# A change to a kernel

A Trainium2 kernel in raw Bass. Each change is traced through the code before it is run; then its result is given, and at the end why.

## The kernel

This version passes the check below. Parts that the changes do not touch are left out, as marked.

~~~python
from contextlib import ExitStack
import math
import concourse.bass as bass
from concourse import mybir
ALU = mybir.AluOpType
ACT = mybir.ActivationFunctionType
AX = mybir.AxisListType
F32 = mybir.dt.float32
BF16 = mybir.dt.bfloat16
I32 = mybir.dt.int32
U8 = mybir.dt.uint8
U16 = mybir.dt.uint16
F32R = mybir.dt.float32r
P = 128
EPS = 1e-5
def flamingo_kernel(nc, x, ctx_in, mask, g_xattn, g_ffn, wq, wk, wv, wo, bo, wg, bg, w1, b1, w2, b2, out):
    B, N, D = x.shape
    S = ctx_in.shape[1]
    INNER = wq.shape[1]
    DH = 64
    H = INNER // DH
    E, _, I = w1.shape
    SCALE = DH ** -0.5
    BIG = 3.3e38
    DC = D // P
    IC = I // P
    QT = N // P
    TT = B * QT
    T = B * N
    CK = 256
    KT = CK // P
    NC = S // CK
# ... lines 33 to 37 left out
    NT = TT + E
    RW = D + 4
    MEAN, VAR, RSTD, TOKEN = D, D + 1, D + 2, D + 3
    NOWHERE = 1 << 30
    sorted_rows = nc.dram_tensor("sorted_rows", [NT * P, RW], F32, kind="Internal").ap()
    with ExitStack() as stack:
        def sb(name, shape, dt=F32):
            return stack.enter_context(nc.sbuf_tensor(name, shape, dt))
# ... lines 46 to 53 left out
        bg_sb = sb("bg_sb", [P, E])
# ... lines 55 to 58 left out
        x_sb = rows[:, :, 0:D]
        mask_sb = sb("mask_sb", [P, TT, S], U8)
        ident = sb("ident", [P, P])
        ident_bf = sb("ident_bf", [P, P], BF16)
        ones = sb("ones", [P, P])
# ... lines 64 to 70 stand in the diff
        eps = sb("eps", [P, 1])
        xnT = sb("xnT", [P, DC, T])
        q_hi = sb("q_hi", [P, M, N], F32R)
        q_lo = sb("q_lo", [P, M, N], F32R)
        rowmin = sb("rowmin", [P, TT, NC])
        fullrow = sb("fullrow", [P, TT])
# ... lines 77 to 83 stand in the diff
        v_sb = sb("v_sb", [P, KT, INNER])
        maskneg = sb("maskneg", [P, QT, CK], BF16)
# ... lines 86 to 110 left out
        def over_probs(shape, dt=F32):
            size = math.prod(shape[1:])
            part = routing[0:shape[0], routed[0]:routed[0] + size]
            routed[0] += size
            if dt != F32:
                part = part.bitcast(dt)
            if len(shape) == 2:
                return part
            return part.rearrange("p (a b) -> p a b", a=shape[1]) if len(shape) == 3 else part
        logits = over_probs([P, TT, E])
        lmax = over_probs([P, TT])
        first_w = sb("first_w", [P, E])
        ismax = over_probs([P, TT, E])
        onehot = over_probs([P, TT, E])
        earlier = over_probs([P, TT, E])
        count = over_probs([P, E])
        fills = over_probs([P, E, TT])
        tiles = over_probs([P, E])
        tile_sum = over_probs([P, E, E])
        tile_off = over_probs([P, E])
        place0 = over_probs([P, E])
# ... lines 132 to 142 stand in the diff
        sxT, h_pre, h_sb, hT = (ffn[:, i] for i in range(4))
        s_bank = [stack.enter_context(nc.psum_tensor(f"s_bank{i}", [P, 2, 512], F32)) for i in range(2)]
        one_bank = [stack.enter_context(nc.psum_tensor(f"bank{i}", [P, 512], F32)) for i in range(4)]
        bank = [s_bank[0][:, 0], s_bank[0][:, 1], s_bank[1][:, 0], s_bank[1][:, 1]] + [b[:] for b in one_bank]
        s_x = [sem(f"s_x{b}") for b in range(B)]
        s_wq = sem("s_wq")
        s_mask = [sem(f"s_mask{b}") for b in range(B)]
# ... lines 150 to 154 left out
        route_const = sem("route_const")
# ... lines 156 to 158 left out
        dve_step = sem("dve_step")
# ... lines 160 to 164 left out
        visit_ready = sem("visit_ready")
# ... lines 166 to 198 left out
        zeroed = sem("zeroed")
# ... lines 200 to 203 left out
        xt2_sb = sem("xt2_sb")
        logit_ps = sem("logit_ps")
        count_ready = sem("count_ready")
        rank_ps = sem("rank_ps")
        place_ready = sem("place_ready")
        table_ready = sem("table_ready")
# ... lines 210 to 215 left out
        empty_ready = sem("empty_ready")
        sxn_ready = sem("sxn_ready")
        sxT_ps = sem("sxT_ps")
        sxT_ready = sem("sxT_ready")
# ... lines 220 to 228 left out
        def chunk_dst(u):
# ... lines 230 to 232 left out
            half = INNER // 512
# ... lines 234 to 240 left out
        def _(sp):
# ... lines 242 to 248 left out
            sp.dma_start(wq_sb[:], wq.rearrange("(c p) n -> p c n", p=P)).then_inc(s_wq, 16)
            load_mask(0)
            for b in range(1, B):
                load_x(b)
                load_mask(b)
            sp.dma_start(wk_sb, wk.rearrange("(c p) n -> p c n", p=P)).then_inc(s_wkv, 16)
# ... lines 255 to 270 stand in the diff
                    sp.dma_start(wo_sb[:], wo.rearrange("(m p) d -> p m d", p=P)).then_inc(s_wo, 16)
                    sp.wait_ge(empty_ready, 2)
                    sp.dma_start(sorted_rows.rearrange("(t p) r -> p t r", p=P),
                                 empty_row[:].unsqueeze(1).broadcast_to([P, NT, RW])).then_inc(s_empty, 16)
            sp.wait_ge(x2_ready, QT)
            sp.dma_start(b2_sb, b2.unsqueeze(0).broadcast_to([P, E, D])).then_inc(s_b2, 16)
            n = sp.snap(done)
            sp.wait_ge(proj_ps, n * UNITS + 1)
            sp.dma_start(w1_sb, w1.rearrange("e (c p) i -> p e c i", p=P)).then_inc(s_w1, 16)
            sp.wait_ge(attn_done, B)
            sp.dma_start(b1_sb, b1.unsqueeze(0).broadcast_to([P, E, I])).then_inc(s_b1, 16)
            sp.dma_start(w2_sb, w2.rearrange("e (c p) d -> p e c d", p=P)).then_inc(s_w2, 16)
            sp.wait_ge(s_sorted, 16 * TT)
            sp.dma_start(srow[:, 0:2, :], sorted_rows[0:2 * P, :].rearrange("(t p) r -> p t r", p=P))\
                .then_inc(s_rows, 16)
            with sp.Fori(1, NT // 2) as i:
                sp.wait_ge(s_rows, i * 16)
# ... lines 288 to 290 left out
            sp.wait_ge(s_rows, 16 * (NT // 2))
        @block.gpsimd
        def _(pool):
            nc.gpsimd.memset(ident[:], 0.0).then_inc(pool_step, 1)
            nc.gpsimd.memset(ident_bf[:], 0.0).then_inc(pool_step, 1)
            nc.gpsimd.memset(eps[:], EPS).then_inc(ident_ready, 1)
            nc.gpsimd.memset(ones[:], 1.0).then_inc(ident_ready, 1)
            for e in range(E):
                nc.gpsimd.memset(first_w[:, e:e + 1], float(E - e)).then_inc(ident_ready, 1)
            pool.wait_ge(pool_step, 2)
# ... lines 301 to 315 stand in the diff
            nc.gpsimd.memset(before[:], 1.0).then_inc(pool_step, 1)
            pool.wait_ge(pool_step, 3)
# ... lines 318 to 323 stand in the diff
            pool.wait_ge(pool_step, 4)
            nc.gpsimd.tensor_tensor(x_sb, x_sb, bo_sb[:].unsqueeze(1).broadcast_to([P, TT, D]),
                                    ALU.add).then_inc(xb_ready, 1)
            pool.wait_ge(s_b2, 16)
            nc.gpsimd.tensor_scalar(b2_sb, b2_sb, gate[:, 1:2], None, ALU.mult).then_inc(b2_ready, 1)
            pool.wait_ge(s_empty, 16)
            pool.wait_ge(place_ready, 1)
            for tt in range(TT):
                nc.gpsimd.indirect_dma_start(out=sorted_rows, in_=rows[:, tt, :], in_offset=None,
                                             out_offset=bass.IndirectOffsetOnAxis(ap=place[:, tt:tt + 1], axis=0))\
                    .then_inc(s_sorted, 16)
            out_rows = out.rearrange("b n d -> (b n) d")
# ... lines 336 to 344 stand in the diff
                                                     out_offset=bass.IndirectOffsetOnAxis(
                                                         ap=srow[:, s, TOKEN:RW].bitcast(I32), axis=0),
                                                     bounds_check=T - 1, oob_is_err=False).then_inc(s_out, 16)
                    pool.reg_add(written, written, 32)
                with pool.Else():
                    pool.nop()
            pool.wait_ge(s_out, pool.snap(written))
        @block.scalar
        def _(act):
            act.dma_start(gate_in[:, 0:1], g_xattn.unsqueeze(0).broadcast_to([P, 1])).then_inc(s_small, 16)
            act.dma_start(gate_in[:, 1:2], g_ffn.unsqueeze(0).broadcast_to([P, 1])).then_inc(s_small, 16)
            act.dma_start(bo_sb[:], bo.unsqueeze(0).broadcast_to([P, D])).then_inc(s_small, 16)
            act.dma_start(bg_sb[:], bg.unsqueeze(0).broadcast_to([P, E])).then_inc(s_small, 16)
# ... lines 358 to 364 left out
            def std2(tt):
                act.wait_ge(var_ready, B + tt + 1)
                nc.scalar.activation(std[:, tt:tt + 1], rows[:, tt, VAR:VAR + 1], ACT.Sqrt,
                                     bias=eps[:]).then_inc(std_ready, 1)
            def take_xt2(tt):
                act.wait_ge(xt2_ps, tt + 1)
                nc.scalar.copy(xnT[:, :, tt * P:(tt + 1) * P],
                               bank[2 + tt % 2][:, 0:D].rearrange("p (c n) -> p c n", c=DC)).then_inc(xt2_sb, 1)
            std1(0)
            act.wait_ge(pro_ps, 1)
# ... lines 375 to 380 stand in the diff
            for b in range(B):
                for m in range(M):
                    act.wait_ge(q_ps, b * M + m + 1)
                    nc.scalar.copy(q_hi[:, m, :], bank[m % 4]).then_inc(q_hi_ready, 1)
# ... lines 385 to 389 left out
                if b == 0:
                    act.wait_ge(pro_ps, 3)
                    nc.scalar.copy(xnT[:, 0, N:T], bank[4]).then_inc(pro_act, 1)
                    act.wait_ge(zeroed, 2)
                else:
# ... lines 395 to 403 stand in the diff
                        act.wait_ge(proj_ps, units + 2)
                        nc.scalar.copy(chunk_dst(0), bank[0]).then_inc(proj_act, 1)
                        for u in range(1, 1 + M // 2):
                            act.wait_ge(proj_ps, units + (u + 2))
                            for dst, src in k_parts(k_hi, u):
                                last = nc.scalar.copy(dst, src)
                            last.then_inc(proj_act, 1)
                        for u in range(1 + M // 2, UNITS, 2):
                            act.wait_ge(proj_ps, units + (u + 2))
                            nc.scalar.copy(chunk_dst(u), bank[u % 4]).then_inc(proj_act, 1)
                        def take_pT(u):
                            act.wait_ge(ptrans_ready, g * 2 + (2 * u + 1))
                            act.wait_ge(o_ready, g + (max(u - 1, 0) + 1))
                            nc.scalar.copy(pT[:, u % 2, 0].rearrange("p t n -> p (t n)"), bank[4]).then_inc(pT_act, 1)
                        def take_rinv(u):
                            act.wait_ge(rinv_ps, g + (u + 1))
                            act.wait_ge(o_taken, g + (max(u - 1, 0) + 1))
                            nc.scalar.copy(rinv_b[:, u % 2, :], bank[7][:, 0:CK]).then_inc(rinv_taken, 1)
# ... lines 422 to 437 left out
                                take_rinv(u - 1)
# ... lines 439 to 444 stand in the diff
                            nc.scalar.activation(w_old[:], w_old[:], ACT.Exp)
                            nc.scalar.activation(w_new[:], w_new[:], ACT.Exp).then_inc(merge_exp, 1)
                            act.reg_add(merges, merges, 1)
# ... lines 448 to 454 left out
            for q in range(QT):
                std2(QT + q)
                if q >= 1:
# ... lines 458 to 469 stand in the diff
                    for s in range(2):
# ... lines 471 to 476 stand in the diff
        def _(dve):
# ... lines 478 to 480 left out
            def then(ins):
                steps[0] += 1
                ins.then_inc(dve_step, 1)
                dve.wait_ge(dve_step, steps[0])
# ... lines 485 to 491 left out
            def norm(a, z, dst, ready):
# ... lines 493 to 495 left out
                for t in range(a, z):
                    nc.vector.tensor_scalar(dst[:, t, :], x_sb[:, t, :], rows[:, t, MEAN:MEAN + 1],
                                            rows[:, t, RSTD:RSTD + 1], ALU.subtract, ALU.mult).then_inc(ready, 1)
# ... lines 499 to 502 left out
            def any_visible(b):
                tiles_b = slice(b * QT, (b + 1) * QT)
                dve.wait_ge(s_mask[b], 16)
                for t in range(b * QT, (b + 1) * QT, 2):
                    pairs = mask_sb[:, t:t + 2, :].rearrange("p t k -> p (t k)").bitcast(U16)
                    last = nc.vector.tensor_reduce(rowmin[:, t:t + 2, :].rearrange("p t c -> p (t c)"),
                                                   pairs.rearrange("p (n k) -> p n k", k=CK // 2), AX.X, ALU.min)
                then(last)
                then(nc.vector.tensor_scalar(rowmin[:, tiles_b], rowmin[:, tiles_b], 257.0, None, ALU.is_ge))
                nc.vector.tensor_reduce(chunkmin[:, b], rowmin[:, tiles_b].rearrange("p q c -> p c q"), AX.X, ALU.min)
                then(nc.vector.tensor_reduce(fullrow[:, tiles_b], rowmin[:, tiles_b], AX.X, ALU.min))
                then(nc.vector.tensor_reduce(fullb[:, b:b + 1], fullrow[:, tiles_b], AX.X, ALU.max))
# ... lines 515 to 523 stand in the diff
            dve.wait_ge(pro_ps, 2)
            nc.vector.tensor_copy(xnT[:, 1, 0:N], bank[5]).then_inc(pro_dve, 1)
# ... lines 526 to 540 left out
            dve.wait_ge(pro_ps, 4)
# ... lines 542 to 550 stand in the diff
                    nc.vector.scalar_tensor_tensor(x_sb[:, tt, :], bank[6 + tt % 2][:, 0:D], gate[:, 0:1], x_sb[:, tt, :],
                                                   ALU.mult, ALU.add).then_inc(x2_ready, 1)
# ... lines 553 to 558 stand in the diff
                else:
                    for m in range(M):
                        take_q(b, m)
                    dve.wait_ge(xb_ready, 1)
# ... lines 563 to 571 stand in the diff
                        g = n * PER
# ... lines 573 to 578 stand in the diff
                                last = nc.vector.tensor_tensor(dst, src, hi.bitcast(F32), ALU.subtract)
# ... lines 580 to 583 left out
                        def take_max(u):
                            m, j = u // 2, u % 2
                            dve.wait_ge(scores_ready, g + (u + 2))
                            nc.vector.tensor_reduce(cmax[:, u % 2], s_bank[u % 2][:].rearrange("p i (h k) -> p i h k", h=2),
                                                    AX.X, ALU.max).then_inc(cmax_done, 1)
                            dve.wait_ge(cmax_done, g + (u + 1))
                            nc.vector.tensor_scalar(negm[:, 2 * j:2 * j + 2, 2 * m:2 * m + 2], cmax[:, u % 2], -SCALE,
                                                    None, ALU.mult).then_inc(negm_ready, 1)
# ... lines 592 to 604 left out
                        def take_o(u):
# ... lines 606 to 609 left out
                            nc.vector.tensor_tensor(dst.rearrange("p s n -> p (s n)"), bank[6][:, 0:CK], rinv_b[:, u % 2, :],
                                                    ALU.mult).then_inc(o_taken, 1)
                        take_max(0)
                        for u in range(PER):
# ... lines 614 to 617 left out
                            if u >= 1:
# ... lines 619 to 624 stand in the diff
                            nc.vector.tensor_tensor(negm_new[:], negm_run[:], negm[:], ALU.min).then_inc(merge_step, 1)
# ... lines 626 to 631 left out
                            nc.vector.tensor_tensor(w_new[:], w_new[:], lsum[:], ALU.mult).then_inc(merge_step, 1)
                            dve.wait_ge(merge_step, ks + 2)
                            nc.vector.tensor_tensor(l_run[:], w_old[:], w_new[:], ALU.add).then_inc(merge_step, 1)
# ... lines 635 to 638 left out
                            nc.vector.tensor_tensor(w_new[:], w_new[:], l_inv[:], ALU.mult).then_inc(merge_step, 1)
# ... lines 640 to 664 left out
                        dve.reg_mov(later, 1)
                    with dve.Else():
# ... lines 667 to 689 stand in the diff
            then(nc.vector.tensor_reduce(tiles, fills, AX.X, ALU.add))
            then(nc.vector.tensor_tensor(tile_sum, tiles.unsqueeze(1).broadcast_to([P, E, E]), e_before[:],
                                         ALU.mult))
            then(nc.vector.tensor_reduce(tile_off, tile_sum, AX.X, ALU.add))
            then(nc.vector.scalar_tensor_tensor(place0, tile_off, float(P), bank[5][:, 0:E], ALU.mult, ALU.add))
            then(nc.vector.tensor_tensor(place_e, earlier, place0.unsqueeze(1).broadcast_to([P, TT, E]),
                                         ALU.add))
# ... lines 697 to 709 stand in the diff
                for s in range(2):
# ... lines 711 to 744 stand in the diff
            pe.sem_inc(scores_ready, 1)
# ... lines 746 to 755 left out
            def visit_sum(b):
                pe.wait_ge(visit_part, b + 1)
                nc.tensor.matmul(bank[6 + b][0:1, 0:NC], ones[:, 0:1], visit_p[:, b, :], start=True, stop=True)\
# ... lines 759 to 761 left out
            pe.wait_ge(pro_dve, 1)
# ... lines 763 to 768 stand in the diff
            def project_tile(tt):
                b, q = tt // QT, tt % QT
                if q >= 2:
                    pe.wait_ge(x2_ready, tt - 1)
# ... lines 773 to 782 left out
            def xn2_transposes(tt):
                pe.wait_ge(xn2_ready, tt + 1)
                if tt >= 2:
                    pe.wait_ge(xt2_sb, tt - 1)
                for c in range(DC):
                    last = nc.tensor.transpose(bank[2 + tt % 2][:, c * P:(c + 1) * P], xn2[:, tt, c * P:(c + 1) * P],
                                               ident[:])
                last.then_inc(xt2_ps, 1)
            def tile_logits(tt):
                pe.wait_ge(xt2_sb, tt + 1)
                for c in range(DC):
                    last = nc.tensor.matmul(bank[4][:, tt * E:(tt + 1) * E], xnT[:, c, tt * P:(tt + 1) * P],
                                            wg_sb[:, c, :], start=(c == 0), stop=(c == DC - 1))
                return last
            for b in range(B):
                for m in range(M):
                    if m >= 4:
                        pe.wait_ge(q_lo_ready, b * M + m - 3)
                    for c in range(DC):
# ... lines 802 to 814 left out
                    output_projection(b - 1)
# ... lines 816 to 824 stand in the diff
                        pe.wait_ge(s_ctx, n * 16 + 16)
                        for c in range(DC):
                            for t in range(KT):
                                last = nc.tensor.transpose(bank[0][:, c * CK + t * P:c * CK + (t + 1) * P],
                                                           ctx_sb[:, t, c * P:(c + 1) * P], ident[:])
                        last.then_inc(proj_ps, 1)
                        pe.wait_ge(proj_act, ua + 1)
                        for u in range(1, UNITS):
# ... lines 833 to 841 left out
                            else:
                                v = u - 1 - M // 2
                                t, half = v // (INNER // 512), v % (INNER // 512)
# ... lines 845 to 897 left out
                        for u in range(PER):
# ... lines 899 to 901 left out
                                values(u - 1)
# ... lines 903 to 908 stand in the diff
                                pe.wait_ge(merge_w, k * M + (m + 1))
# ... lines 910 to 923 left out
            for tt in range(QT):
                xn2_transposes(tt)
# ... lines 926 to 932 stand in the diff
                project_tile(QT + q)
                tile_logits(QT + q - 2)
                xn2_transposes(QT + q - 1)
            tile_logits(TT - 2)
            xn2_transposes(TT - 1)
            tile_logits(TT - 1).then_inc(logit_ps, 1)
            pe.wait_ge(route_const, 1)
            pe.wait_ge(count_ready, 1)
            nc.tensor.matmul(bank[5][:, 0:E], before[:], count, start=True, stop=True)
            nc.tensor.matmul(bank[5][:, E:2 * E], ones[:], count, start=True, stop=True).then_inc(rank_ps, 1)
# ... lines 943 to 959 stand in the diff
                            last = nc.tensor.matmul(bank[2 + s][:, 0:I], sxT[:, s, c * P:(c + 1) * P],
# ... lines 961 to 966 stand in the diff
                            last = nc.tensor.transpose(bank[4 + s][:, ic * P:(ic + 1) * P],
                                                       h_sb[:, s, ic * P:(ic + 1) * P], ident[:])
                        last.then_inc(hT_ps, 1)
                    for s in range(2):
                        pe.wait_ge(hT_ready, 2 * i + (s + 1))
                        pe.wait_ge(y_taken, 2 * i + (s + 1))
                        for ic in range(IC):
                            last = nc.tensor.matmul(bank[6 + s][:, 0:D], hT[:, s, ic * P:(ic + 1) * P],
# ... lines 975 to 982 stand in the diff
    import numpy as _np
# ... lines 984 to 992 left out
    shape = inputs['x'].shape
# ... lines 994 to 997 left out
~~~

## The check

Each version is built for the chip and then run in the instruction-level simulator with its race detector on. The run must end, and the outputs must be finite and agree with the reference within bounds. A version can fail by a data race, a semaphore race, a deadlock, NaN or inf, wrong values, a read of memory that it has not written, or a refusal by the build. The simulator fills memory that was never written with NaN and refuses most reads of bytes that still belong to an earlier tile.

## Change 1, to the kernel above

~~~diff
--- before.py
+++ after.py
@@ -64,7 +64,7 @@
         before = sb("before", [P, P])
         e_before = sb("e_before", [P, E, E])
         tile_start = sb("tile_start", [P, TT])
-        tile_no = sb("tile_no", [1, NT])
+        tile_no = sb("tile_no", [1, NT + 2])
         empty_row = sb("empty_row", [P, RW])
         stats = sb("stats", [P, TT, 6])
         std = sb("std", [P, TT])
@@ -77,7 +77,11 @@
         chunkmin = sb("chunkmin", [P, B, NC])
         fullb = sb("fullb", [P, B])
         visit_p = sb("visit_p", [P, B, NC])
-        visit = sb("visit", [1, B * NC], I32)
+        visited = sb("visited", [1, NC])
+        visit_cmp = sb("visit_cmp", [1, NC + 1, NC])
+        visit_cum = sb("visit_cum", [1, NC])
+        visit_no = sb("visit_no", [1, NC + 1])
+        visit = sb("visit", [1, B * (NC + 2)], I32)
         ctx_sb = sb("ctx_sb", [P, KT, D])
         k_hi = sb("k_hi", [P, M, 2, CK], F32R)
         k_lo = sb("k_lo", [P, M, 2, CK], F32R)
@@ -132,11 +136,13 @@
         place_e = over_probs([P, TT, E])
         place_f = over_probs([P, TT])
         place = over_probs([P, TT], I32)
-        tile_cmp = over_probs([1, NT, E - 1])
-        expert_f = over_probs([1, NT])
+        tile_cmp = over_probs([1, NT + 2, E - 1])
+        expert_f = over_probs([1, NT + 2])
         tiles_used = over_probs([1, 1])
-        tile_expert = over_probs([1, NT], I32)
-        pair_used = over_probs([1, NT // 2], I32)
+        tile_expert = over_probs([1, NT + 2], I32)
+        pair_used = over_probs([1, NT // 2])
+        pairs_f = over_probs([1, 1])
+        pairs = over_probs([1, 1], I32)
         srow = o_flat[:, E * D:E * D + NT * RW].rearrange("p (t r) -> p t r", r=RW)
         sxn = o_flat[:, E * D + NT * RW:E * D + NT * RW + 2 * D].rearrange("p (s d) -> p s d", d=D)
         ffn = pT[:].rearrange("p a h k n -> p (a h k n)").rearrange("p (b s n) -> p b s n", b=4, s=2)
@@ -255,16 +261,23 @@
             sp.dma_start(wv_sb, wv.rearrange("(c p) n -> p c n", p=P)).then_inc(s_wkv, 16)
             done = sp.alloc_register("sp_done")
             sp.reg_mov(done, 0)
+            left = sp.alloc_register("sp_left")
+            chunk = sp.alloc_register("sp_chunk")
             for b in range(B):
                 sp.wait_ge(visit_ready, b + 1)
-                with sp.Fori(0, NC) as c:
-                    flag = sp.value_load(visit[0:1, bass.ds(c + b * NC, 1)], min_val=0, max_val=1)
-                    with sp.If(flag > 0):
+                sp.reg_mov(left, sp.value_load(visit[0:1, b * (NC + 2):b * (NC + 2) + 1], min_val=1, max_val=NC))
+                sp.reg_mov(chunk, sp.value_load(visit[0:1, b * (NC + 2) + 1:b * (NC + 2) + 2], min_val=0, max_val=NC - 1))
+                with sp.Fori(0, NC) as i:
+                    with sp.If(sp.snap(left) > 0):
+                        c = sp.snap(chunk, min_val=0, max_val=NC - 1)
                         n = sp.snap(done)
                         sp.wait_ge(proj_ps, n * UNITS + 1)
                         sp.dma_start(ctx_sb[:], ctx_in[b, bass.ds(c * CK, CK), :]
                                      .rearrange("(t p) d -> p t d", p=P)).then_inc(s_ctx, 16)
+                        sp.reg_mov(chunk, sp.value_load(visit[0:1, bass.ds(i + (b * (NC + 2) + 2), 1)], min_val=0,
+                                                        max_val=NC - 1))
                         sp.reg_add(done, done, 1)
+                        sp.reg_add(left, left, -1)
                     with sp.Else():
                         sp.nop()
                 if b == 0:
@@ -301,15 +314,11 @@
             for m in (ident, ident_bf):
                 nc.gpsimd.affine_select(out=m[:], in_=m[:], compare_op=ALU.not_equal, fill=1.0, base=0,
                                         pattern=[[-1, P]], channel_multiplier=1).then_inc(ident_ready, 1)
-            for k in (k_hi, k_lo):
-                nc.gpsimd.memset(k[:].bitcast(F32), 0.0).then_inc(zeroed, 1)
-            nc.gpsimd.memset(empty_row[:, 0:TOKEN], 0.0).then_inc(empty_ready, 1)
-            nc.gpsimd.memset(empty_row[:, TOKEN:RW].bitcast(I32), NOWHERE).then_inc(empty_ready, 1)
             nc.gpsimd.iota(rows[:, :, TOKEN:RW].rearrange("p t o -> p (t o)").bitcast(I32), pattern=[[P, TT]], base=0,
                            channel_multiplier=1)
             nc.gpsimd.iota(tile_start[:], pattern=[[P, TT]], base=0, channel_multiplier=0,
                            allow_small_or_imprecise_dtypes=True)
-            nc.gpsimd.iota(tile_no[:], pattern=[[1, NT]], base=0, channel_multiplier=0,
+            nc.gpsimd.iota(tile_no[:], pattern=[[1, NT + 2]], base=0, channel_multiplier=0,
                            allow_small_or_imprecise_dtypes=True)
             nc.gpsimd.iota(e_before[:], pattern=[[-1, E], [1, E]], base=0, channel_multiplier=0,
                            allow_small_or_imprecise_dtypes=True)
@@ -318,6 +327,10 @@
             nc.gpsimd.tensor_scalar(e_before[:], e_before[:], 0.0, None, ALU.is_lt)
             nc.gpsimd.affine_select(out=before[:], in_=before[:], compare_op=ALU.is_gt, fill=0.0, base=0,
                                     pattern=[[1, P]], channel_multiplier=-1).then_inc(route_const, 1)
+            for k in (k_hi, k_lo):
+                nc.gpsimd.memset(k[:].bitcast(F32), 0.0).then_inc(zeroed, 1)
+            nc.gpsimd.memset(empty_row[:, 0:TOKEN], 0.0).then_inc(empty_ready, 1)
+            nc.gpsimd.memset(empty_row[:, TOKEN:RW].bitcast(I32), NOWHERE).then_inc(empty_ready, 1)
             pool.wait_ge(gate_ready, 1)
             pool.wait_ge(ln_ready, TT)
             nc.gpsimd.tensor_scalar(bo_sb[:], bo_sb[:], gate[:, 0:1], None, ALU.mult).then_inc(pool_step, 1)
@@ -336,9 +349,9 @@
             pool.wait_ge(table_ready, 1)
             written = pool.alloc_register("pool_written")
             pool.reg_mov(written, 0)
+            used = pool.value_load(pairs[0:1, 0:1], min_val=TT // 2, max_val=NT // 2)
             for i in range(NT // 2):
-                flag = pool.value_load(pair_used[0:1, i:i + 1], min_val=0, max_val=1)
-                with pool.If(flag > 0):
+                with pool.If(used > i):
                     for s in range(2 * i, 2 * i + 2):
                         pool.wait_ge(y_taken, s + 3)
                         nc.gpsimd.indirect_dma_start(out=out_rows, in_=srow[:, s, 0:D], in_offset=None,
@@ -375,6 +388,7 @@
             nc.scalar.copy(xnT[:, 0, 0:N], bank[4]).then_inc(pro_act, 1)
             done = act.alloc_register("act_done")
             act.reg_mov(done, 0)
+            left = act.alloc_register("act_left")
             merges = act.alloc_register("act_merges")
             act.reg_mov(merges, 0)
             later = act.alloc_register("act_later")
@@ -395,9 +409,9 @@
                     for q in range(QT):
                         std2(q)
                 act.wait_ge(visit_ready, b + 1)
-                with act.Fori(0, NC) as c:
-                    flag = act.value_load(visit[0:1, bass.ds(c + b * NC, 1)], min_val=0, max_val=1)
-                    with act.If(flag > 0):
+                act.reg_mov(left, act.value_load(visit[0:1, b * (NC + 2):b * (NC + 2) + 1], min_val=1, max_val=NC))
+                with act.Fori(0, NC) as i:
+                    with act.If(act.snap(left) > 0):
                         n = act.snap(done)
                         units = n * UNITS
                         g = n * PER
@@ -439,6 +453,7 @@
                         take_pT(PER - 1)
                         take_rinv(PER - 1)
                         act.reg_add(done, done, 1)
+                        act.reg_add(left, left, -1)
                         with act.If(act.snap(later) > 0):
                             k = act.snap(merges)
                             act.wait_ge(merge_arg, k + 1)
@@ -458,12 +473,9 @@
                     take_xt2(QT + q - 1)
             take_xt2(TT - 1)
             act.wait_ge(table_ready, 1)
+            act.reg_mov(left, act.value_load(pairs[0:1, 0:1], min_val=TT // 2, max_val=NT // 2))
             with act.Fori(0, NT // 2) as i:
-                flag = act.value_load(pair_used[0:1, bass.ds(i, 1)], min_val=0, max_val=1)
-                with act.If(flag > 0):
-                    for s in range(2):
-                        act.wait_ge(sxT_ps, 2 * i + (s + 1))
-                        nc.scalar.copy(sxT[:, s, :], bank[s][:, 0:D]).then_inc(sxT_ready, 1)
+                with act.If(act.snap(left) > 0):
                     for s in range(2):
                         act.wait_ge(h_pre_ready, 2 * i + (s + 1))
                         nc.scalar.activation(h_sb[:, s, :], h_pre[:, s, :], ACT.Gelu).then_inc(h_ready, 1)
@@ -471,6 +483,7 @@
                         act.wait_ge(hT_ps, 2 * i + (s + 1))
                         act.wait_ge(y_ps, 2 * i + (s + 1))
                         nc.scalar.copy(hT[:, s, :], bank[4 + s][:, 0:I]).then_inc(hT_ready, 1)
+                    act.reg_add(left, left, -1)
                 with act.Else():
                     act.nop()
         @block.vector
@@ -515,9 +528,20 @@
                 nc.vector.tensor_tensor(visit_p[:, b], fullb[:, b:b + 1].broadcast_to([P, NC]), chunkmin[:, b],
                                         ALU.subtract).then_inc(visit_part, 1)
             def to_visit(b):
+                dve.wait_ge(route_const, 1)
                 dve.wait_ge(visit_ps, b + 1)
-                nc.vector.tensor_scalar(visit[:, b * NC:(b + 1) * NC], bank[6 + b][0:1, 0:NC], -P + 0.5, None,
-                                        ALU.is_gt).then_inc(visit_ready, 1)
+                then(nc.vector.tensor_scalar(visited[:], bank[6 + b][0:1, 0:NC], -P + 0.5, None, ALU.is_gt))
+                then(nc.vector.tensor_tensor(visit_cmp[:, 0:NC, :], visited[:].unsqueeze(1).broadcast_to([1, NC, NC]),
+                                             e_before[0:1, 1:NC + 1, 0:NC], ALU.mult))
+                then(nc.vector.tensor_reduce(visit_cum[:], visit_cmp[:, 0:NC, :], AX.X, ALU.add))
+                then(nc.vector.tensor_tensor(visit_cmp[:, :, 0:NC - 1],
+                                             visit_cum[:, 0:NC - 1].unsqueeze(1).broadcast_to([1, NC + 1, NC - 1]),
+                                             tile_no[:, 0:NC + 1].unsqueeze(2).broadcast_to([1, NC + 1, NC - 1]),
+                                             ALU.is_le))
+                then(nc.vector.tensor_reduce(visit_no[:], visit_cmp[:, :, 0:NC - 1], AX.X, ALU.add))
+                at = b * (NC + 2)
+                nc.vector.tensor_copy(visit[:, at:at + 1], visit_cum[:, NC - 1:NC])
+                nc.vector.tensor_copy(visit[:, at + 1:at + NC + 2], visit_no[:]).then_inc(visit_ready, 1)
             dve.wait_ge(s_x[0], 16)
             variance(range(QT))
             norm(0, QT, xn, ln_ready)
@@ -542,9 +566,34 @@
             nc.vector.tensor_copy(xnT[:, 1, N:T], bank[5]).then_inc(pro_dve, 1)
             done = dve.alloc_register("dve_done")
             dve.reg_mov(done, 0)
+            left = dve.alloc_register("dve_left")
+            chunk = dve.alloc_register("dve_chunk")
             merges = dve.alloc_register("dve_merges")
             dve.reg_mov(merges, 0)
             later = dve.alloc_register("dve_later")
+            def route(b):
+                half = slice(b * QT, (b + 1) * QT)
+                shape = [P, QT, E]
+                dve.wait_ge(logit_ps, b + 1)
+                then(nc.vector.tensor_tensor(logits[:, half], bank[4][:, b * QT * E:(b + 1) * QT * E]
+                                             .rearrange("p (t e) -> p t e", e=E),
+                                             bg_sb[:].unsqueeze(1).broadcast_to(shape), ALU.add))
+                then(nc.vector.tensor_reduce(lmax[:, half], logits[:, half], AX.X, ALU.max))
+                then(nc.vector.tensor_tensor(ismax[:, half], logits[:, half],
+                                             lmax[:, half].unsqueeze(2).broadcast_to(shape), ALU.is_equal))
+                then(nc.vector.tensor_tensor(ismax[:, half], ismax[:, half],
+                                             first_w[:].unsqueeze(1).broadcast_to(shape), ALU.mult))
+                then(nc.vector.tensor_reduce(lmax[:, half], ismax[:, half], AX.X, ALU.max))
+                then(nc.vector.tensor_tensor(onehot[:, half], ismax[:, half],
+                                             lmax[:, half].unsqueeze(2).broadcast_to(shape), ALU.is_equal))
+                if b == 0:
+                    then(nc.vector.memset(earlier[:, 0, :], 0.0))
+                    for tt in range(1, QT + 1):
+                        then(nc.vector.tensor_tensor(earlier[:, tt, :], earlier[:, tt - 1, :], onehot[:, tt - 1, :],
+                                                     ALU.add))
+                else:
+                    nc.vector.tensor_reduce(count, onehot.rearrange("p t e -> p e t"), AX.X, ALU.add)\
+                        .then_inc(count_ready, 1)
             def after_attention(b):
                 for tt in range(b * QT, (b + 1) * QT):
                     dve.wait_ge(wo_ready, tt + 1)
@@ -553,6 +602,8 @@
                     dve.wait_ge(x2_ready, tt + 1)
                     variance([tt])
                     norm(tt, tt + 1, xn2, xn2_ready)
+                    if tt == QT + 1:
+                        route(0)
             for b in range(B):
                 if b == 0:
                     dve.wait_ge(zeroed, 2)
@@ -563,9 +614,11 @@
                     after_attention(b - 1)
                 dve.reg_mov(later, 0)
                 dve.wait_ge(visit_ready, b + 1)
-                with dve.Fori(0, NC) as c:
-                    flag = dve.value_load(visit[0:1, bass.ds(c + b * NC, 1)], min_val=0, max_val=1)
-                    with dve.If(flag > 0):
+                dve.reg_mov(left, dve.value_load(visit[0:1, b * (NC + 2):b * (NC + 2) + 1], min_val=1, max_val=NC))
+                dve.reg_mov(chunk, dve.value_load(visit[0:1, b * (NC + 2) + 1:b * (NC + 2) + 2], min_val=0, max_val=NC - 1))
+                with dve.Fori(0, NC) as i:
+                    with dve.If(dve.snap(left) > 0):
+                        c = dve.snap(chunk, min_val=0, max_val=NC - 1)
                         n = dve.snap(done)
                         slot = dve.snap(dve.snap(later, min_val=0, max_val=1) * (B - b) + b, min_val=0, max_val=B)
                         units = n * UNITS
@@ -573,6 +626,8 @@
                         dve.wait_ge(scores_ready, g + 1)
                         nc.vector.tensor_scalar(maskneg[:], mask_sb[:, b * QT:(b + 1) * QT, bass.ds(c * CK, CK)],
                                                 -BIG, None, ALU.mult).then_inc(mask_ready, 1)
+                        dve.reg_mov(chunk, dve.value_load(visit[0:1, bass.ds(i + (b * (NC + 2) + 2), 1)], min_val=0,
+                                                        max_val=NC - 1))
                         for u in range(1, 1 + M // 2):
                             dve.wait_ge(proj_act, n * UNITS_ACT + (u + 1))
                             for (dst, src), (hi, _) in zip(k_parts(k_lo, u), k_parts(k_hi, u)):
@@ -619,6 +674,7 @@
                                 take_o(u - 1)
                         take_o(PER - 1)
                         dve.reg_add(done, done, 1)
+                        dve.reg_add(left, left, -1)
                         with dve.If(dve.snap(later) > 0):
                             k = dve.snap(merges)
                             ks = k * 6
@@ -667,23 +723,9 @@
                         dve.nop()
                 nc.vector.memset(cmax[:], 0.0).then_inc(attn_done, 1)
             after_attention(B - 1)
-            dve.wait_ge(logit_ps, 1)
-            then(nc.vector.tensor_tensor(logits, bank[4][:, 0:TT * E].rearrange("p (t e) -> p t e", e=E),
-                                         bg_sb[:].unsqueeze(1).broadcast_to([P, TT, E]), ALU.add))
-            then(nc.vector.tensor_reduce(lmax, logits, AX.X, ALU.max))
-            then(nc.vector.tensor_tensor(ismax, logits, lmax.unsqueeze(2).broadcast_to([P, TT, E]),
-                                         ALU.is_equal))
-            then(nc.vector.tensor_tensor(ismax, ismax, first_w[:].unsqueeze(1).broadcast_to([P, TT, E]),
-                                         ALU.mult))
-            then(nc.vector.tensor_reduce(lmax, ismax, AX.X, ALU.max))
-            then(nc.vector.tensor_tensor(onehot, ismax, lmax.unsqueeze(2).broadcast_to([P, TT, E]),
-                                         ALU.is_equal))
-            nc.vector.tensor_reduce(count, onehot.rearrange("p t e -> p e t"), AX.X, ALU.add)\
-                .then_inc(count_ready, 1)
-            then(nc.vector.memset(earlier[:, 0, :], 0.0))
-            for tt in range(1, TT):
+            route(1)
+            for tt in range(QT + 1, TT):
                 then(nc.vector.tensor_tensor(earlier[:, tt, :], earlier[:, tt - 1, :], onehot[:, tt - 1, :], ALU.add))
-            dve.wait_ge(route_const, 1)
             dve.wait_ge(rank_ps, 1)
             then(nc.vector.tensor_tensor(fills, bank[5][:, E:2 * E].unsqueeze(2).broadcast_to([P, E, TT]),
                                          tile_start[:].unsqueeze(1).broadcast_to([P, E, TT]), ALU.is_gt))
@@ -697,13 +739,15 @@
             then(nc.vector.tensor_tensor(place_e, place_e, onehot, ALU.mult))
             then(nc.vector.tensor_reduce(place_f, place_e, AX.X, ALU.add))
             nc.vector.tensor_copy(place, place_f).then_inc(place_ready, 1)
-            then(nc.vector.tensor_tensor(tile_cmp, tile_off[0:1, 1:E].unsqueeze(1).broadcast_to([1, NT, E - 1]),
-                                         tile_no[:].unsqueeze(2).broadcast_to([1, NT, E - 1]), ALU.is_le))
+            then(nc.vector.tensor_tensor(tile_cmp, tile_off[0:1, 1:E].unsqueeze(1).broadcast_to([1, NT + 2, E - 1]),
+                                         tile_no[:].unsqueeze(2).broadcast_to([1, NT + 2, E - 1]), ALU.is_le))
             nc.vector.tensor_reduce(expert_f, tile_cmp, AX.X, ALU.add)
             then(nc.vector.tensor_tensor(tiles_used, tile_off[0:1, E - 1:E], tiles[0:1, E - 1:E], ALU.add))
             nc.vector.tensor_copy(tile_expert, expert_f)
-            nc.vector.tensor_tensor(pair_used, tile_no[:].rearrange("p (i s) -> p i s", s=2)[:, :, 0],
-                                    tiles_used.broadcast_to([1, NT // 2]), ALU.is_lt).then_inc(table_ready, 1)
+            then(nc.vector.tensor_tensor(pair_used, tile_no[:, 0:NT].rearrange("p (i s) -> p i s", s=2)[:, :, 0],
+                                         tiles_used.broadcast_to([1, NT // 2]), ALU.is_lt))
+            then(nc.vector.tensor_reduce(pairs_f, pair_used, AX.X, ALU.add))
+            nc.vector.tensor_copy(pairs, pairs_f).then_inc(table_ready, 1)
             dve.wait_ge(table_ready, 1)
             def norm_pair(i):
                 dve.wait_ge(s_rows, i * 16 + 16)
@@ -711,34 +755,50 @@
                     row = srow[:, bass.ds(2 * i + s, 1), :].rearrange("p t r -> p (t r)")
                     nc.vector.tensor_scalar(sxn[:, s, :], row[:, 0:D], row[:, MEAN:MEAN + 1], row[:, RSTD:RSTD + 1],
                                             ALU.subtract, ALU.mult).then_inc(sxn_ready, 1)
-            def finish_pair(i, more):
-                flag = dve.value_load(pair_used[0:1, bass.ds(i, 1)], min_val=0, max_val=1)
-                with dve.If(flag > 0):
-                    experts = [dve.value_load(tile_expert[0:1, bass.ds(2 * i + s, 1)], min_val=0, max_val=E - 1)
-                               for s in range(2)]
+            def take_sxT(i):
+                for s in range(2):
+                    dve.wait_ge(sxT_ps, 2 * i + (s + 1))
+                    nc.vector.tensor_copy(sxT[:, s, :], bank[s][:, 0:D]).then_inc(sxT_ready, 1)
+            next_experts = [dve.alloc_register(f"dve_expert{s}") for s in range(2)]
+            def load_experts(i):
+                for s in range(2):
+                    dve.reg_mov(next_experts[s], dve.value_load(tile_expert[0:1, bass.ds(2 * i + s, 1)], min_val=0,
+                                                                max_val=E - 1))
+            def expert_pair(i, more):
+                with dve.If(dve.snap(left) > 0):
+                    experts = [dve.snap(r, min_val=0, max_val=E - 1) for r in next_experts]
+                    if more:
+                        norm_pair(i + 1)
                     for s, e in enumerate(experts):
                         dve.wait_ge(h_ps, 2 * i + (s + 1))
                         nc.vector.tensor_tensor(h_pre[:, s, :], bank[2 + s][:, 0:I],
                                                 b1_sb[:, bass.ds(e, 1), :].rearrange("p e i -> p (e i)"),
                                                 ALU.add).then_inc(h_pre_ready, 1)
                     if more:
-                        norm_pair(i + 1)
-                    for s, e in enumerate(experts):
-                        row = srow[:, bass.ds(2 * i + s, 1), :].rearrange("p t r -> p (t r)")[:, 0:D]
+                        take_sxT(i + 1)
+                    out_rows = [srow[:, bass.ds(2 * i + s, 1), :].rearrange("p t r -> p (t r)")[:, 0:D] for s in range(2)]
+                    for row, e in zip(out_rows, experts):
                         nc.vector.tensor_tensor(row, row, b2_sb[:, bass.ds(e, 1), :].rearrange("p e d -> p (e d)"),
                                                 ALU.add).then_inc(b2_added, 1)
+                    if more:
+                        load_experts(i + 1)
+                    for s, row in enumerate(out_rows):
                         dve.wait_ge(b2_added, 2 * i + (s + 1))
                         dve.wait_ge(y_ps, 2 * i + (s + 3))
                         nc.vector.scalar_tensor_tensor(row, bank[6 + s][:, 0:D], gate[:, 1:2], row, ALU.mult,
                                                        ALU.add).then_inc(y_taken, 1)
+                    dve.reg_add(left, left, -1)
                 with dve.Else():
                     dve.nop()
+            dve.reg_mov(left, dve.value_load(pairs[0:1, 0:1], min_val=TT // 2, max_val=NT // 2))
+            load_experts(0)
             dve.wait_ge(s_b1, 16)
             dve.wait_ge(b2_ready, 1)
             norm_pair(0)
+            take_sxT(0)
             with dve.Fori(0, NT // 2 - 1) as i:
-                finish_pair(i, True)
-            finish_pair(NT // 2 - 1, False)
+                expert_pair(i, True)
+            expert_pair(NT // 2 - 1, False)
         @block.tensor
         def _(pe):
             pe.sem_inc(proj_ps, 1)
@@ -763,6 +823,7 @@
             pe.wait_ge(s_wq, 16)
             done = pe.alloc_register("pe_done")
             pe.reg_mov(done, 0)
+            left = pe.alloc_register("pe_left")
             merges = pe.alloc_register("pe_merges")
             pe.reg_mov(merges, 0)
             later = pe.alloc_register("pe_later")
@@ -816,9 +877,9 @@
                 pe.wait_ge(visit_ready, b + 1)
                 pe.wait_ge(q_lo_ready, (b + 1) * M)
                 pe.reg_mov(later, 0)
-                with pe.Fori(0, NC) as cc:
-                    flag = pe.value_load(visit[0:1, bass.ds(cc + b * NC, 1)], min_val=0, max_val=1)
-                    with pe.If(flag > 0):
+                pe.reg_mov(left, pe.value_load(visit[0:1, b * (NC + 2):b * (NC + 2) + 1], min_val=1, max_val=NC))
+                with pe.Fori(0, NC) as i:
+                    with pe.If(pe.snap(left) > 0):
                         n = pe.snap(done)
                         g = n * PER
                         ua, ud = n * UNITS_ACT, n * UNITS_DVE
@@ -903,6 +964,7 @@
                             transposes(u)
                         values(PER - 1)
                         pe.reg_add(done, done, 1)
+                        pe.reg_add(left, left, -1)
                         with pe.If(pe.snap(later) > 0):
                             k = pe.snap(merges)
                             for m in range(M):
@@ -926,7 +988,8 @@
             pe.wait_ge(attn_done, B)
             project_tile(QT)
             for tt in range(QT):
-                tile_logits(tt)
+                last = tile_logits(tt)
+            last.then_inc(logit_ps, 1)
             project_tile(QT + 1)
             xn2_transposes(QT)
             for q in range(2, QT):
@@ -943,17 +1006,21 @@
             pe.wait_ge(s_w1, 16)
             pe.wait_ge(s_w2, 16)
             pe.wait_ge(table_ready, 1)
-            with pe.Fori(0, NT // 2) as i:
-                flag = pe.value_load(pair_used[0:1, bass.ds(i, 1)], min_val=0, max_val=1)
-                with pe.If(flag > 0):
-                    e = [pe.value_load(tile_expert[0:1, bass.ds(2 * i + s, 1)], min_val=0, max_val=E - 1)
-                         for s in range(2)]
-                    for s in range(2):
-                        pe.wait_ge(sxn_ready, 2 * i + (s + 1))
-                        for c in range(DC):
-                            last = nc.tensor.transpose(bank[s][:, c * P:(c + 1) * P],
-                                                       sxn[:, s, c * P:(c + 1) * P], ident[:])
-                        last.then_inc(sxT_ps, 1)
+            pe.reg_mov(left, pe.value_load(pairs[0:1, 0:1], min_val=TT // 2, max_val=NT // 2))
+            next_experts = [pe.alloc_register(f"pe_expert{s}") for s in range(2)]
+            def load_experts(i):
+                for s in range(2):
+                    pe.reg_mov(next_experts[s], pe.value_load(tile_expert[0:1, bass.ds(2 * i + s, 1)], min_val=0,
+                                                              max_val=E - 1))
+            def pair_transposes(i):
+                for s in range(2):
+                    pe.wait_ge(sxn_ready, 2 * i + (s + 1))
+                    for c in range(DC):
+                        last = nc.tensor.transpose(bank[s][:, c * P:(c + 1) * P], sxn[:, s, c * P:(c + 1) * P], ident[:])
+                    last.then_inc(sxT_ps, 1)
+            def expert_pair(i, more):
+                with pe.If(pe.snap(left) > 0):
+                    e = [pe.snap(r, min_val=0, max_val=E - 1) for r in next_experts]
                     for s in range(2):
                         pe.wait_ge(sxT_ready, 2 * i + (s + 1))
                         for c in range(DC):
@@ -961,6 +1028,9 @@
                                                     w1_sb[:, bass.ds(e[s], 1), c, :].rearrange("p e i -> p (e i)"),
                                                     start=(c == 0), stop=(c == DC - 1))
                         last.then_inc(h_ps, 1)
+                    if more:
+                        pair_transposes(i + 1)
+                        load_experts(i + 1)
                     for s in range(2):
                         pe.wait_ge(h_ready, 2 * i + (s + 1))
                         for ic in range(IC):
@@ -975,8 +1045,14 @@
                                                     w2_sb[:, bass.ds(e[s], 1), ic, :].rearrange("p e d -> p (e d)"),
                                                     start=(ic == 0), stop=(ic == IC - 1))
                         last.then_inc(y_ps, 1)
+                    pe.reg_add(left, left, -1)
                 with pe.Else():
                     pe.nop()
+            load_experts(0)
+            pair_transposes(0)
+            with pe.Fori(0, NT // 2 - 1) as i:
+                expert_pair(i, True)
+            expert_pair(NT // 2 - 1, False)
 _INS = ['x', 'ctx_1024', 'mask_BxSxS2_bk1', 'g_xattn', 'g_ffn', 'L0_xattn_Wq', 'L0_xattn_Wk', 'L0_xattn_Wv',
         'L0_xattn_Wo', 'L0_xattn_bo', 'L0_ffn_Wg', 'L0_ffn_bg', 'L0_ffn_W1', 'L0_ffn_b1', 'L0_ffn_W2', 'L0_ffn_b2']
 def kernel(**inputs):
~~~

### Trace

**Step 1. Hunks, in order.**
- Buffers: `tile_no` grows to NT + 2; new `visited`, `visit_cmp`, `visit_cum`, `visit_no`; `visit` becomes B * (NC + 2) int32.
- Overlays: `tile_cmp`, `expert_f`, `tile_expert` grow; `pair_used` becomes F32; `pairs_f`, `pairs` are new.
- SP: a counter `left` and a chunk number `chunk` replace the flag per chunk.
- Pool: the `k_hi`/`k_lo` and `empty_row` memsets move behind `route_const`; the output loop tests `used > i`.
- ACT: `left` counters; the `sxT` copies leave this engine.
- DVE: `to_visit` builds a list; `route(b)` handles half the tokens, and `route(0)` runs in `after_attention` at tt == QT + 1; expert loop reordered, with `take_sxT` and `load_experts`.
- PE: `logit_ps` now rises twice; the expert loop transposes the next pair early.

**Step 2. Numbers.** `xnT[:, 0, N:T]` takes one bank of 512 columns, and B = 2 follows from `bank[6 + b]` and `route(1)`. So N = 512, QT = 4, TT = 8, T = 1024. `xnT` slices 0 and 1 give DC = 2. E and S are not printed; `e_before[0:1, 1:NC + 1, 0:NC]` needs E >= NC + 1, which the printed lines do not decide.

**Step 3. The visit list.** `e_before[i, j]` is 1 where j < i. Rows 1..NC against columns 0..NC-1 give j <= k, so `visit_cum` is an inclusive running count. With NC = 4 and visited = 1,0,1,1, cum is 1,1,2,3. Counting cum[0:3] <= k gives k=0: 0, k=1: 2, k=2: 3, k=3: 3, k=4: 3, the right chunk numbers clipped at NC - 1. The count stands at b*(NC+2) and the NC + 1 numbers after it. The loop's last load, i = NC - 1, reads offset b*(NC+2) + NC + 1, the last entry of that block. Can the count be 0, below `min_val=1`? A skipped chunk needs fullb = 0 and chunkmin = 1 on every partition; all chunks skipped would make every row's minimum 1, hence fullb = 1. The two contradict, so at least one chunk is visited.

**Step 4. Ordering of that list.** Does DVE read `tile_no` and `e_before` before Pool writes them? `dve.wait_ge(route_const, 1)` precedes, and route_const rises after both. Pool waits only on its own pool_step on the printed way there, so no cycle appears. Each dependent DVE op is separated by `then`. The count copy has no increment, but the later copy on the same strict FIFO engine raises visit_ready.

**Step 5. Moved Pool memsets.** `k_hi`/`k_lo` are used after `wait_ge(zeroed, 2)` on ACT and DVE; `empty_row` after `sp.wait_ge(empty_ready, 2)`. Both waits remain, and the increments still occur before Pool waits for gate_ready.

**Step 6. Chunk registers.** SP snaps `chunk` into `c`, issues the load, then rewrites the register. DVE uses `c` in `maskneg` before its rewrite. Every engine lowers `left` once per visited chunk, and SP, ACT, DVE and PE see the same count.

**Step 7. Expert loop, first trips.** `norm_pair(0)` raises sxn_ready to 2, PE transposes into banks 0 and 1, and `take_sxT(0)` waits sxT_ps 1 and 2. In pair 0, does `norm_pair(1)` overwrite `sxn` under the transposes? `take_sxT(0)` already waited for them. PE's `pair_transposes(1)` rewrites banks 0/1 only after sxT_ready 1 and 2. `take_sxT(1)` rewrites `sxT` after both h_ps waits of pair 0, so the w1 matmuls have finished. `h_pre` of pair 1 follows the y_ps waits `2 * i + (s + 3)` of pair 0, which presuppose two starting credits.

**Step 8. Expert loop, middle and last.** On the last used pair before the end, PE and DVE both prepare pair i + 1 and then skip it; the waits balance. The peeled call at NT//2 - 1 has `more` False. `load_experts(i + 1)` reaches index NT - 1, inside NT + 2. The snapped `e` is taken before the registers change. `pairs` is at least TT//2 = 4, since 1024 tokens need at least 8 tiles.

**Step 9. The split routing: values and liveness.** `route(0)` fills `earlier[0..4]`, and the later loop fills 5..7 after `route(1)` writes `onehot[4..7]`. `count` reads all 8 once both halves are there. DVE waits `logit_ps >= 1`, raised by `tile_logits(3)`, which PE issues before `project_tile(5)`; DVE's tile 5 needs only that projection afterwards, so no cycle forms.

**Step 10. The split routing: bank[4].** `route(0)` starts by reading `bank[4][:, 0:4*E]` on DVE. What does PE do meanwhile? After logit_ps = 1: `project_tile(5)`, `xn2_transposes(4)`, then for q = 2 `project_tile(6)`, then `tile_logits(4)`, which writes `bank[4][:, 4*E:5*E]`. Columns are disjoint, but bank and all quadrants are the same. The Trainium skill's PSUM page says a TensorE write and a VectorE read of one bank and quadrant at once raise a collision, even on disjoint columns.

**Step 11. Does any wait close it?**
- `project_tile(6)` waits `x2_ready >= 5`, raised at DVE tile 4, before `route(0)`.
- `xn2_transposes(4)` waits `xn2_ready >= 5`, also tile 4.
- `tile_logits(4)` waits `xt2_sb >= 5`. ACT's `take_xt2(4)` follows `std2(5)`, which needs tile 5's variance. DVE raises that before tile 5's norm and before `route(0)`.

None of these follows DVE's read. In the other direction, DVE waits only for `logit_ps >= 1`, which precedes `tile_logits(4)`. The two are also close in time: after std2(5), ACT and PE go to logits(4) while DVE norms tile 5 and reads bank 4. The lines left out of `project_tile` are not seen; a wait there on something after the read would be needed, and `route(0)` has no named increment between its read and tile 6 other than dve_step.

**Step 12. Later logits.** `tile_logits(5)` needs `take_xt2(5)`, which follows `std2(6)`, whose variance comes after `route(0)`. That one is ordered. The old code waited for all logits before its single read; the split removed that protection.

**Step 13. Weighing.** The visit list and the expert pipeline hold on the printed lines. The one open pair is DVE's read of bank 4 in `route(0)` against PE's `tile_logits(QT)`. It is a PSUM bank conflict that nothing printed orders, so a race report is the forecast; the remaining doubt is the hidden lines and whether disjoint columns of a bank are reported.

Verdict before the run: it fails with a data race (chance of passing: 24 in 100).

### Result

The version failed with a data race.

~~~text
PsumBankConflict: PSUM bank conflict (core 0): PE WRITE(bank0) and the earlier DVE READ(bank0) both use PSUM bank 4, partitions 0-31, and nothing orders them: the earlier instruction is DVE instruction #323 and engine PE is only synchronized with DVE instructions through #320.
Prior Instruction I-2718 : DVE TensorTensor wait:S[logit_ps]>=1 out=[dt.float32@probs_set:[[2048, 128], [1, 32]]] in=[dt.float32@bank0_set:[[512, 128], [1, 32]], dt.float32@bg_sb_set:[[8, 128], [0, 4], [1, 8]]] op=AluOpType.add  update:S[dve_step]++1
Current Instruction I-4668 :  PE Matmult wait:S[xt2_sb]>=5 out=[dt.float32@bank0_set+32:[[512, 128], [1, 8]]] in=[dt.float32@wg_sb_set:[[16, 128], [1, 8]], dt.float32@xnT_set+512:[[2048, 128], [1, 128]]] start_tensor_calc=True stop_tensor_calc=False tile_size=(128, 128) tile_position=(0, 0) 
~~~

## Trying a fix

Steps 10 and 11 found it. DVE instruction #323, I-2718, reads bank 4 in `route(0)`; PE's I-4668, `tile_logits(QT)`, waits only `xt2_sb` >= 5 and reaches DVE through #320. Giving each half its own bank, 4 + tt // QT, removes the shared bank without another wait.

~~~diff
--- before.py
+++ after.py
@@ -576,5 +576,5 @@
                 shape = [P, QT, E]
                 dve.wait_ge(logit_ps, b + 1)
-                then(nc.vector.tensor_tensor(logits[:, half], bank[4][:, b * QT * E:(b + 1) * QT * E]
+                then(nc.vector.tensor_tensor(logits[:, half], bank[4 + b][:, b * QT * E:(b + 1) * QT * E]
                                              .rearrange("p (t e) -> p t e", e=E),
                                              bg_sb[:].unsqueeze(1).broadcast_to(shape), ALU.add))
@@ -853,5 +853,5 @@
                 pe.wait_ge(xt2_sb, tt + 1)
                 for c in range(DC):
-                    last = nc.tensor.matmul(bank[4][:, tt * E:(tt + 1) * E], xnT[:, c, tt * P:(tt + 1) * P],
+                    last = nc.tensor.matmul(bank[4 + tt // QT][:, tt * E:(tt + 1) * E], xnT[:, c, tt * P:(tt + 1) * P],
                                             wg_sb[:, c, :], start=(c == 0), stop=(c == DC - 1))
                 return last
~~~

Tiles 4 to 7 now write bank 5 while `route(0)` reads bank 4. Earlier use of bank 5 should be over by `attn_done`, and the rank matmuls into it wait for `count_ready`, which DVE raises after its read in `route(1)`. No semaphore count or allocation changes, so no new deadlock is expected. The remaining risk is a second fault in the reordered expert loop or the visit list, which the first stop could have hidden. Chance of passing: 85 in 100.

The patched version passed the check.

The patched version passed: with each half of the logits in its own bank, no race was reported, and nothing else stopped the run; it was not run on a chip. The patch cures the fault. It adds no wait and keeps the early `route(0)`; it gives up only bank 5 as free space until `route(1)` has read it. The forecast's "Earlier use of bank 5 should be over by `attn_done`" rests partly on left-out lines.

## Why change 1 failed

The deciding rule is in the Trainium skill's PSUM page: two engines may not use one bank and quadrant at once, even at disjoint columns. Before the change VectorE read the logits once, after TensorE had written all of them, so no write of logits was left to meet that read. On a chip (not run) an overlap would raise `PSUM_COLLISION` and could return wrong logits.

The trace in hindsight. Steps 10 and 11 decided the case and hold. Step 12 is also right: `tile_logits(5)` is ordered through `std2(6)`. The result settles both doubts of step 13: no left-out line orders the pair, and disjoint columns are reported. Step 2 left E open; the offset 32, which is 4 * E, and the `bg_sb` row of 8 give 8. Step 7's two starting credits of `y_ps` rest on left-out lines. The pass of the patched version bears out step 13's view that the visit list and the expert pipeline hold.

To carry over. When one late PSUM read is split so that part of it runs earlier, list the producer's remaining writes to that bank in the quadrants the read covers, at any columns, and follow each write's waits back to see whether they come after the new read.
